# A change to a kernel

A Trainium2 kernel in raw Bass. Each change is traced through the code before it is run; then its result is given, and at the end why.

## The kernel

This version passes the check below.

~~~python
from contextlib import ExitStack
import concourse.bass as bass
from concourse import mybir
F32 = mybir.dt.float32
I32 = mybir.dt.int32
U8 = mybir.dt.uint8
ALU = mybir.AluOpType
ACT = mybir.ActivationFunctionType
P = 128
FIELDS = 32
QUADS = P // FIELDS
BATCH = 512
DIM = 256
CHUNKS = DIM // P
GROUPS = BATCH // QUADS
SLOTS = FIELDS // QUADS
H1 = 512
H2 = 256
N1 = H1 // P
N2 = H2 // P
DENSE = 16
ROW_BYTES = DIM * 4
BLOCK = 128
BLOCKS = BATCH // BLOCK
BLOCK_GROUPS = BLOCK // QUADS
HOTS = (0, 4, 4, 4)
HOT = max(HOTS)
HOT_CHUNKS = 8
HOT_BATCH = BATCH - BLOCK
UNIT = tuple((l, b) for b in range(BLOCKS - 1) for l in range(HOT - HOTS[b + 1], HOT))
UNITS = len(UNIT)
UNIT_STEPS = HOT_CHUNKS * CHUNKS
MASKS = 3
COLD = tuple(FIELDS - hot for hot in HOTS)
OWN = tuple(QUADS * cold for cold in COLD)
BLOCK_FETCHES = tuple(BLOCK_GROUPS - hot for hot in HOTS)
FIRST_FETCH = tuple(sum(BLOCK_FETCHES[:b]) for b in range(BLOCKS))
FETCHES = sum(BLOCK_FETCHES)
PAIRS = FETCHES // 2
RING = 24
PARTS = tuple((BLOCK_GROUPS * b + first, BLOCK_GROUPS * b + end) for b in range(BLOCKS)
              for first, end in (((0, 16), (16, 32)) if b < BLOCKS - 1 else
                                 ((0, 8), (8, 16), (16, 24), (24, 32))))
SET = 32
SETS = BLOCK // SET
FIRST_SET = len(PARTS) - SETS
HALF = FIELDS // 2
FOURS = HALF // QUADS
PACKED = FOURS + 1
MOVED = ((2, 11, 20, 0), (1, 7, 24, 1), (0, 3, 28, 2))
MOVED_ALONE = HALF - 1
MOVES = len(MOVED) + FOURS
SINGLE = (43, 83, 109)
SP_ROWS = 320
ACT_ROWS = P * len(SINGLE) - SP_ROWS
ACT_ROW_PAIRS = range(10, 42)
LOAD = 32
GATHERED = tuple(n for n in range(FETCHES) if n not in SINGLE)
FIRST_IDLE_PASSES = 26
IDLE_PASSES = 6
SET_AT = {52: 0, 54: 1}
def block_of(fetch):
    return max(b for b in range(BLOCKS) if fetch >= FIRST_FETCH[b])
def group_of(fetch):
    b = block_of(fetch)
    return BLOCK_GROUPS * b + fetch - FIRST_FETCH[b]
def groups_by(pair):
    fetch = 2 * pair + 2
    return group_of(fetch) if fetch < FETCHES else GROUPS
def last_pair(b):
    return (FIRST_FETCH[b] + BLOCK_FETCHES[b]) // 2 - 1
def dots_by_pair():
    at = {}
    for part, (_, end) in enumerate(PARTS[:-2]):
        ready = next(pair for pair in range(PAIRS) if groups_by(pair) >= end)
        if part >= FIRST_SET:
            first, pieces = ready + 1, ((0, 4), (4, 8))
        elif end == BLOCK_GROUPS * (BLOCKS - 1):
            first, pieces = ready + 2, ((0, 4), (4, 8))
        else:
            first, pieces = ready + 2, ((0, 2), (2, 4), (4, 6), (6, 8))
        for i, piece in enumerate(pieces):
            at.setdefault(first + i, []).append((part, piece))
    return at
DOTS_AT = dots_by_pair()
MOVE_AT = {22: 0, 36: 1, 47: 2}
def mlp_stages():
    at = {}
    for n in range(2 * N1):
        at.setdefault(24 + n, []).append(("h1", 0, n // 2, n % 2, 2))
    for m in range(N2):
        at.setdefault(33 + m, []).append(("h2", 0, m))
    at.setdefault(36, []).append(("y", 0))
    for n in range(N1):
        at.setdefault(38 + n, []).append(("h1", 1, n // 2, n % 2, 2))
    for m in range(2, N1):
        at.setdefault(41 + m, []).append(("h1", 1, m, 0, 1))
    for m in range(N2):
        at.setdefault(46, []).append(("h2", 1, m))
    at.setdefault(48, []).append(("y", 1))
    for m in range(N1):
        at.setdefault(48 + m, []).append(("h1", 2, m, 0, 1))
    for m in range(N2):
        at.setdefault(53, []).append(("h2", 2, m))
    at.setdefault(55, []).append(("y", 2))
    return at
MLP_AT = mlp_stages()
def lookups_by_pair():
    at = {}
    pair = 1
    for unit in range(UNITS):
        first = 0
        for steps in (5, 5, 6) if unit in (0, 1, 2, 7, 8, 9) else (4, 4, 4, 4):
            at[pair] = (unit, first, first + steps)
            first += steps
            pair += 1
    return at
LOOKUP_AT = lookups_by_pair()
UNIT_END = {unit: pair for pair, (unit, _, end) in LOOKUP_AT.items() if end == UNIT_STEPS}
FIRST_USE = {l: min(n for n, (table, _) in enumerate(UNIT) if table == l) for l, _ in UNIT}
UNIT_START = {unit: pair for pair, (unit, first, _) in LOOKUP_AT.items() if first == 0}
LOAD_AT = {1: ("table", 1, 0), 2: ("table", 1, 1), 4: ("table", 2, 0), 5: ("table", 2, 1), 6: ("ids", 1),
           7: ("table", 3, 0), 8: ("table", 3, 1), 9: ("ids", 2),
           **{10 + n: ("w1_packed", n) for n in range(PACKED)}, 16: ("w2",),
           **{24 + n: ("w1", n) for n in range(SLOTS)}}
def tower_kernel(nc, ids, single_ids, hot_ids, hot_tables, tables, dense, w1, w1_packed, w2, vectors, y):
    with ExitStack() as ctx:
        def sb(name, shape, dt=F32):
            return ctx.enter_context(nc.sbuf_tensor(name, shape, dt))
        def psum(name, shape):
            return ctx.enter_context(nc.psum_tensor(name, shape, F32))
        def sem(name):
            return ctx.enter_context(nc.semaphore(name))
        ids_sb = sb("ids_sb", [P, 2, FETCHES], I32)
        idx = sb("idx", [P, FETCHES], I32)
        ident = sb("ident", [P, P])
        rows = sb("rows", [P, RING, DIM])
        single_sb = sb("single_sb", [1, 2, SP_ROWS + ACT_ROWS], I32)
        row_at = sb("row_at", [1, SP_ROWS + ACT_ROWS], I32)
        single_rows = sb("single_rows", [P, len(SINGLE), DIM])
        hot_ids_sb = sb("hot_ids_sb", [P, BLOCKS - 1, HOT, BLOCK], I32)
        hot_number_i = sb("hot_number_i", [P, HOT_CHUNKS], I32)
        hot_number = sb("hot_number", [P, HOT_CHUNKS])
        hot_sb = sb("hot_sb", [P, HOT, HOT_CHUNKS, DIM])
        mask = sb("mask", [P, MASKS, HOT_CHUNKS, BLOCK])
        hot_xt = sb("hot_xt", [P, CHUNKS, HOT_BATCH, HOT])
        xt = sb("xt", [P, 2, CHUNKS, 2, QUADS, FIELDS])
        last_xt = sb("last_xt", [P, BLOCKS - 1, CHUNKS, HOT, QUADS, FIELDS])
        z = sb("z", [P, SLOTS, BATCH])
        z_alone = sb("z_alone", [P, BATCH - BLOCK])
        w1_sb = sb("w1_sb", [P, SLOTS, H1])
        w1_packed_sb = sb("w1_packed_sb", [P, PACKED, H1])
        w2_sb = sb("w2_sb", [P, N1, H2])
        vec_sb = sb("vec_sb", [P, N1 + 2 * N2])
        h1 = sb("h1", [P, N1, BLOCK])
        sums = sb("sums", [P, SETS, H1])
        adder = sb("adder", [P, SET])
        h2 = sb("h2", [P, N2, BLOCK])
        y_row = sb("y_row", [1, BATCH])
        single_u8 = single_rows[:].bitcast(U8)
        tables_u8 = tables.rearrange("r d -> (r d)").bitcast(U8)
        b1 = vec_sb[:, 0:N1]
        b2 = vec_sb[:, N1:N1 + N2]
        w3 = vec_sb[:, N1 + N2:N1 + 2 * N2]
        xt_ps = psum("xt_ps", [P, 2, CHUNKS, 2, P])
        gram_ps = psum("gram_ps", [P, 3, 16, FIELDS])
        hot_ps = psum("hot_ps", [P, 4, BLOCK])
        act_ps = psum("act_ps", [P, 4, BLOCK])
        dve_ps = psum("dve_ps", [P, 4, BLOCK])
        h1_ps = [act_ps[:, 0, :], dve_ps[:, 0, :], act_ps[:, 1, :], dve_ps[:, 1, :]]
        h2_ps = [act_ps[:, 2, :], dve_ps[:, 2, :]]
        y_ps = dve_ps[0:1, 3, :]
        hot_bank = hot_ps[:].rearrange("p a b -> p (a b)")
        last_banks = [gram_ps[:, n].rearrange("p a b -> p (a b)")[:, 0:H1 // 2]
                      for n in ((len(PARTS) - 2) % 3, (len(PARTS) - 3) % 3)]
        ids_loaded = sem("ids_loaded")
        single_loaded = sem("single_loaded")
        hot_ids_loaded = [sem(f"hot_ids_loaded_{n}") for n in range(BLOCKS - 1)]
        hot_loaded = [[sem(f"hot_loaded_{l}_{n}") for n in range(2)] for l in range(HOT)]
        dense_loaded = sem("dense_loaded")
        w1_loaded = sem("w1_loaded")
        w1_packed_loaded = sem("w1_packed_loaded")
        z_zeroed = sem("z_zeroed")
        dense_alone_loaded = sem("dense_alone_loaded")
        moved = [sem(f"moved_{b}") for b in range(BLOCKS - 1)]
        w2_loaded = sem("w2_loaded")
        vec_loaded = sem("vec_loaded")
        idx_ready = sem("idx_ready")
        row_summed = sem("row_summed")
        row_at_ready = sem("row_at_ready")
        ident_zeroed = sem("ident_zeroed")
        ident_ready = sem("ident_ready")
        numbered = sem("numbered")
        number_ready = sem("number_ready")
        mask_ready = sem("mask_ready")
        looked_up = sem("looked_up")
        hot_copied = sem("hot_copied")
        rows_landed = [sem(f"rows_landed_{n}") for n in range(RING)]
        single_landed = [sem(f"single_landed_{n}") for n in range(len(SINGLE))]
        transposed = sem("transposed")
        xt_ready = sem("xt_ready")
        xt_last_dve = sem("xt_last_dve")
        xt_last_act = sem("xt_last_act")
        hot_placed = sem("hot_placed")
        hot_placed_last = sem("hot_placed_last")
        gram_done = sem("gram_done")
        adder_ready = sem("adder_ready")
        set_done = sem("set_done")
        set_copied = sem("set_copied")
        last_set_done = sem("last_set_done")
        last_set_act = sem("last_set_act")
        last_set_dve = sem("last_set_dve")
        z_dve = sem("z_dve")
        z_act = sem("z_act")
        h1_done = sem("h1_done")
        h1_act = sem("h1_act")
        h1_dve = sem("h1_dve")
        h2_done = sem("h2_done")
        h2_act = sem("h2_act")
        h2_dve = sem("h2_dve")
        y_done = sem("y_done")
        y_copied = sem("y_copied")
        y_stored = sem("y_stored")
        z_by_quad = z[:].rearrange("p s (g q) -> p q g s", q=QUADS)
        def copy_dots(copy, quads, part, piece):
            first, end = PARTS[part]
            for q, jq in [(q, jq) for q in quads for jq in range(QUADS)][piece[0]:piece[1]]:
                if first < BLOCK_GROUPS * (BLOCKS - 1):
                    last = copy(
                        z_by_quad[FIELDS * jq:FIELDS * (jq + 1), q, first:end, :].rearrange(
                            "p g (h s) -> p g h s", s=FOURS),
                        gram_ps[FIELDS * q:FIELDS * (q + 1), part % 3, 0:end - first, :].rearrange(
                            "p g (h j s) -> p j g h s", j=QUADS, s=FOURS)[:, jq])
                    continue
                lo = 1 if jq == 0 else 0
                last = copy(
                    z_by_quad[FIELDS * jq:FIELDS * (jq + 1), q, first:end, lo:SLOTS],
                    gram_ps[FIELDS * q:FIELDS * (q + 1), part % 3, 0:end - first, SLOTS * jq + lo:SLOTS * (jq + 1)])
            return last
        def copy_own(copy, pair, places):
            bank = pair % 2
            if block_of(2 * pair) == 0:
                return copy(xt[:, bank, :, places].rearrange("p k l q f -> p (k l q f)"),
                            xt_ps[:, bank, :, places].rearrange("p k l r -> p (k l r)"))
            b = block_of(2 * pair)
            return copy(xt[:, bank, :, places].rearrange("p k l q f -> p (k l) q f")[:, :, :, 0:COLD[b]],
                        xt_ps[:, bank, :, places, 0:OWN[b]].rearrange("p k l (q f) -> p (k l) q f", q=QUADS))
        def copy_shared(copy, fetch, ps, chunks, count):
            b = block_of(fetch)
            field = fetch - FIRST_FETCH[b]
            to = last_xt[:, b - 1, chunks, 0:HOTS[b]].rearrange("p k g q f -> p k (g q) f")
            return copy(to[:, :, :, field:field + count].rearrange("p k s f -> p k f s"), ps)
        def place_hot(copy, pair):
            s = QUADS * group_of(2 * pair) - BLOCK
            b = block_of(2 * pair)
            return copy(xt[:, pair % 2].rearrange("p k l q f -> p k (l q) f")[:, :, :, COLD[b]:FIELDS],
                        hot_xt[:, :, s:s + 2 * QUADS, HOT - HOTS[b]:HOT])
        def place_hot_last(copy, b):
            s = BLOCK * b - QUADS * HOTS[b]
            return copy(last_xt[:, b - 1, :, 0:HOTS[b]].rearrange("p k g q f -> p k (g q) f")[:, :, :, COLD[b]:FIELDS],
                        hot_xt[:, :, s:s + QUADS * HOTS[b], HOT - HOTS[b]:HOT])
        def fetch_rows(engine, kind, lo, hi):
            _, starts = nc.values_load_multi_w_load_instructions(
                row_at[:, lo:hi], engines=[kind], min_val=0, max_val=(tables.shape[0] - 1) * ROW_BYTES,
                skip_runtime_bounds_check_because="each DMA checks its own address against the table's end")
            for n, start in enumerate(starts):
                at, p = divmod(lo + n, P)
                yield engine.dma_start(single_u8[p:p + 1, at, :], tables_u8[bass.ds(start, ROW_BYTES)]
                                       ).then_inc(single_landed[at], 16)
        block = ctx.enter_context(nc.Block())
        @block.sync
        def _(sp):
            sp.dma_start(ids_sb[:], ids).then_inc(ids_loaded, 16)
            sp.dma_start(single_sb[:], single_ids).then_inc(single_loaded, 16)
            sp.wait_ge(row_at_ready, 1)
            for lo in range(0, SP_ROWS, LOAD):
                for _ in fetch_rows(sp, mybir.EngineType.SP, lo, min(lo + LOAD, SP_ROWS)):
                    pass
            sp.wait_ge(y_copied, BLOCKS)
            sp.dma_start(y.rearrange("b o -> o b"), y_row[:]).then_inc(y_stored, 16)
            sp.wait_ge(y_stored, 16)
        @block.gpsimd
        def _(pool):
            nc.gpsimd.iota(hot_number_i[:], pattern=[[1, HOT_CHUNKS]], base=0,
                           channel_multiplier=HOT_CHUNKS).then_inc(numbered, 1)
            nc.gpsimd.memset(ident[:], 0.0).then_inc(ident_zeroed, 1)
            pool.wait_ge(ident_zeroed, 1)
            nc.gpsimd.affine_select(out=ident[:], in_=ident[:], compare_op=ALU.not_equal, fill=1.0,
                                    base=0, pattern=[[-1, P]], channel_multiplier=1).then_inc(ident_ready, 1)
            pool.wait_ge(idx_ready, 1)
            for n, fetch in enumerate(GATHERED):
                if n == RING:
                    pool.wait_ge(idx_ready, 2)
                if n >= RING:
                    pool.wait_ge(transposed, GATHERED[n - RING] + 1)
                pool.indirect_dma_start(rows[:, n % RING, :], None, tables,
                                        bass.IndirectOffsetOnAxis(idx[:, fetch:fetch + 1], 0)
                                        ).then_inc(rows_landed[n % RING], 16)
        @block.tensor
        def _(pe):
            def fetched(fetch):
                if fetch in SINGLE:
                    n = SINGLE.index(fetch)
                    pe.wait_ge(single_landed[n], 16 * P)
                    return single_rows[:, n, :]
                n = GATHERED.index(fetch)
                pe.wait_ge(rows_landed[n % RING], 16 * (n // RING + 1))
                return rows[:, n % RING, :]
            def transpose_fetch(fetch):
                x = fetched(fetch)
                for k in range(CHUNKS):
                    last = nc.tensor.transpose(xt_ps[:, fetch // 2 % 2, k, fetch % 2, :], x[:, P * k:P * (k + 1)],
                                               ident[:])
                last.then_inc(transposed, 1)
            def gram_group(g, group_xt):
                part = max(n for n in range(len(PARTS)) if g >= PARTS[n][0])
                at = g - PARTS[part][0]
                if at == 0 and part >= 3:
                    pe.wait_ge(z_dve, part - 2)
                    pe.wait_ge(z_act, part - 2)
                for k in range(CHUNKS):
                    for q in range(QUADS):
                        x = group_xt[:, k, q, :]
                        last = nc.tensor.matmul(gram_ps[FIELDS * q:FIELDS * (q + 1), part % 3, at, :],
                                                x, x, start=(k == 0), stop=(k == CHUNKS - 1))
                last.then_inc(gram_done, 1)
            def gram_fetch(fetch):
                gram_group(group_of(fetch), xt[:, fetch // 2 % 2, :, fetch % 2])
            def gram_last(b):
                pe.wait_ge(hot_placed_last, b)
                for n in range(HOTS[b]):
                    gram_group(BLOCK_GROUPS * (b + 1) - HOTS[b] + n, last_xt[:, b - 1, :, n])
            def wait_placed(pair):
                if block_of(2 * pair) > 0:
                    pe.wait_ge(hot_placed, pair - last_pair(0))
            def gram_pair(pair):
                pe.wait_ge(xt_ready, pair + 1)
                wait_placed(pair)
                for place in range(2):
                    gram_fetch(2 * pair + place)
                b = block_of(2 * pair)
                if b and pair == last_pair(b):
                    gram_last(b)
            def look_up(unit, first, end):
                l, b = UNIT[unit]
                for step in range(first, end):
                    k, c = divmod(step, HOT_CHUNKS)
                    if step == 0:
                        pe.wait_ge(mask_ready, unit + 1)
                        if unit:
                            pe.wait_ge(hot_copied, unit)
                    if unit == FIRST_USE[l] and k == 0 and c % (HOT_CHUNKS // 2) == 0:
                        pe.wait_ge(hot_loaded[l][2 * c // HOT_CHUNKS], 16)
                    last = nc.tensor.matmul(hot_ps[:, k, :], hot_sb[:, l, c, P * k:P * (k + 1)],
                                            mask[:, unit % MASKS, c, :],
                                            start=(c == 0), stop=(c == HOT_CHUNKS - 1))
                if end == UNIT_STEPS:
                    last.then_inc(looked_up, 1)
            def idle(passes):
                for _ in range(passes):
                    nc.tensor.transpose(hot_ps[:, 0, :], ident[:], ident[:])
            def h1_part(b, m, n, count):
                if n == 0:
                    if m == 0 and b:
                        pe.wait_ge(h2_act, b)
                    elif m == 1 and b:
                        pe.wait_ge(y_copied, b)
                    elif m >= 2:
                        pe.wait_ge(h1_dve if m % 2 else h1_act, 2 * b + 1)
                if n == 0 and m == 0:
                    parts = sum(end <= BLOCK_GROUPS * (b + 1) for _, end in PARTS)
                    pe.wait_ge(z_dve, parts)
                    pe.wait_ge(z_act, parts)
                    if b == 0:
                        pe.wait_ge(dense_alone_loaded, 16)
                        pe.wait_ge(w1_packed_loaded, 16 * PACKED)
                    pe.wait_ge(moved[b], 16 * MOVES)
                middle = PACKED - PACKED // count
                for s in range(middle * n, PACKED if n == count - 1 else middle):
                    samples = slice(BLOCK * b, BLOCK * (b + 1))
                    last = nc.tensor.matmul(h1_ps[m], w1_packed_sb[:, s, P * m:P * (m + 1)],
                                            z[:, FOURS + s, samples] if s < FOURS else z_alone[:, samples],
                                            start=(s == 0), stop=(s == PACKED - 1))
                if n == count - 1:
                    last.then_inc(h1_done, 1)
            def multiply_set(n, ps, features):
                if n == 0:
                    pe.wait_ge(dense_loaded, 16)
                    pe.wait_ge(w1_loaded, 16 * SLOTS)
                pe.wait_ge(z_dve, FIRST_SET + n + 1)
                pe.wait_ge(z_act, FIRST_SET + n + 1)
                first = BLOCK * (BLOCKS - 1) + SET * n
                for s in range(SLOTS):
                    q = s % QUADS
                    last = nc.tensor.matmul(ps[SET * q:SET * (q + 1), :], z[:, s, first:first + SET],
                                            w1_sb[:, s, features], start=(s < QUADS), stop=(s >= QUADS))
                return last
            def first_sets(n):
                if n:
                    pe.wait_ge(set_copied, n)
                multiply_set(n, hot_bank, slice(0, H1)).then_inc(set_done, 1)
            def add_set(n, m):
                return nc.tensor.matmul(h1_ps[m][:, SET * n:SET * (n + 1)], sums[:, n, P * m:P * (m + 1)], adder[:])
            def add_first_set(n):
                pe.wait_ge(h2_act, BLOCKS - 1)
                pe.wait_ge(y_copied, BLOCKS - 1)
                pe.wait_ge(adder_ready, 1)
                pe.wait_ge(set_copied, n + 1)
                for m in range(N1):
                    add_set(n, m)
            def h2_part(b, m):
                if b == 0:
                    pe.wait_ge(w2_loaded, 16)
                pe.wait_ge(h1_act, 2 * b + 2)
                for k in (0, 2, 1, 3):
                    if m == 0 and k % 2:
                        pe.wait_ge(h1_dve, 2 * b + k // 2 + 1)
                    last = nc.tensor.matmul(h2_ps[m], w2_sb[:, k, P * m:P * (m + 1)],
                                            h1[:, k, :], start=(k == 0), stop=(k == N1 - 1))
                last.then_inc(h2_done, 1)
            def y_all(b):
                if b == 0:
                    pe.wait_ge(vec_loaded, 16)
                pe.wait_ge(h2_dve, b + 1)
                for m in reversed(range(N2)):
                    if m == 0:
                        pe.wait_ge(h2_act, b + 1)
                    last = nc.tensor.matmul(y_ps, w3[:, m:m + 1], h2[:, m, :],
                                            start=(m == N2 - 1), stop=(m == 0))
                last.then_inc(y_done, 1)
            def mlp_at(pair):
                for kind, *what in MLP_AT.get(pair, ()):
                    if kind == "h1":
                        h1_part(*what)
                    elif kind == "h2":
                        h2_part(*what)
                    else:
                        y_all(*what)
            pe.wait_ge(ident_ready, 1)
            idle(FIRST_IDLE_PASSES)
            for place in range(2):
                transpose_fetch(place)
            for pair in range(1, PAIRS - 1):
                for place in range(2):
                    transpose_fetch(2 * pair + place)
                gram_pair(pair - 1)
                if pair in LOOKUP_AT:
                    look_up(*LOOKUP_AT[pair])
                mlp_at(pair)
                if pair in SET_AT:
                    first_sets(SET_AT[pair])
            gram_pair(PAIRS - 2)
            for n in range(len(SET_AT)):
                add_first_set(n)
            transpose_fetch(FETCHES - 2)
            pe.wait_ge(xt_ready, PAIRS)
            wait_placed(PAIRS - 1)
            gram_fetch(FETCHES - 2)
            idle(IDLE_PASSES)
            x = fetched(FETCHES - 1)
            for k in range(CHUNKS):
                last = nc.tensor.transpose(xt_ps[:, k, 0, 0, :], x[:, P * k:P * (k + 1)], ident[:])
            last.then_inc(transposed, 1)
            idle(IDLE_PASSES)
            pe.wait_ge(xt_last_dve, 1)
            pe.wait_ge(xt_last_act, 1)
            gram_fetch(FETCHES - 1)
            gram_last(BLOCKS - 1)
            first_sets(SETS - 2)
            for n, ps in enumerate(last_banks):
                multiply_set(SETS - 1, ps, slice(H1 // 2 * n, H1 // 2 * (n + 1))).then_inc(last_set_done, 1)
            add_first_set(SETS - 2)
            pe.wait_ge(last_set_dve, 1)
            add_set(SETS - 1, 0)
            pe.wait_ge(last_set_act, 1)
            add_set(SETS - 1, 2).then_inc(h1_done, 2)
            add_set(SETS - 1, 1)
            add_set(SETS - 1, 3).then_inc(h1_done, 2)
            b = BLOCKS - 1
            for m in range(N2):
                h2_part(b, m)
            y_all(b)
        def last_own(copy, k):
            return copy(xt[:, (PAIRS - 1) % 2, k, 1, :, 0:COLD[-1]],
                        xt_ps[:, k, 0, 0, 0:OWN[-1]].rearrange("p (q f) -> p q f", q=QUADS))
        def last_shared(copy, k):
            return copy_shared(copy, FETCHES - 1, xt_ps[:, k, 0:1, 0:1, OWN[-1]:P], slice(k, k + 1), 1)
        @block.vector
        def _(dve):
            dve.wait_ge(ids_loaded, 16)
            for lo, hi in ((0, RING + 1), (RING + 1, FETCHES)):
                nc.vector.tensor_tensor(idx[:, lo:hi], ids_sb[:, 0, lo:hi], ids_sb[:, 1, lo:hi],
                                        ALU.add).then_inc(idx_ready, 1)
            dve.wait_ge(single_loaded, 16)
            nc.vector.tensor_tensor(row_at[:], single_sb[:, 0, :], single_sb[:, 1, :],
                                    ALU.add).then_inc(row_summed, 1)
            dve.wait_ge(row_summed, 1)
            nc.vector.tensor_scalar(row_at[:], row_at[:], ROW_BYTES, None, ALU.mult).then_inc(row_at_ready, 1)
            nc.vector.memset(z_alone[:], 0.0).then_inc(z_zeroed, 1)
            dve.wait_ge(numbered, 1)
            nc.vector.tensor_copy(hot_number[:], hot_number_i[:]).then_inc(number_ready, 1)
            def make_mask(unit):
                l, b = UNIT[unit]
                if unit == 0:
                    dve.wait_ge(number_ready, 1)
                if unit == 0 or b != UNIT[unit - 1][1]:
                    dve.wait_ge(hot_ids_loaded[b], 16)
                if unit >= MASKS:
                    dve.wait_ge(looked_up, unit - MASKS + 1)
                for c in range(HOT_CHUNKS):
                    last = nc.vector.tensor_scalar(mask[:, unit % MASKS, c, :],
                                                   hot_ids_sb[:, b, l, :],
                                                   hot_number[:, c:c + 1], None, ALU.is_equal)
                last.then_inc(mask_ready, 1)
            def copy_pair(pair):
                dve.wait_ge(transposed, 2 * pair + 2)
                if block_of(2 * pair):
                    copy_shared(nc.vector.tensor_copy, 2 * pair, xt_ps[:, pair % 2, :, :, OWN[block_of(2 * pair)]:P],
                                slice(0, CHUNKS), 2)
                copy_own(nc.vector.tensor_copy, pair, slice(0, 2)).then_inc(xt_ready, 1)
            def dots(part, piece):
                dve.wait_ge(gram_done, PARTS[part][1])
                last = copy_dots(nc.vector.tensor_copy, (0, 1), part, piece)
                if piece[1] == 8:
                    last.then_inc(z_dve, 1)
            def h1_relu(b, m):
                dve.wait_ge(h1_done, N1 * b + m + 1)
                nc.vector.tensor_scalar(h1[:, m, :], h1_ps[m], b1[:, m:m + 1], 0.0,
                                        ALU.add, ALU.max).then_inc(h1_dve, 1)
            def h2_relu(b):
                dve.wait_ge(h2_done, N2 * b + 2)
                nc.vector.tensor_scalar(h2[:, 1, :], h2_ps[1], b2[:, 1:2], 0.0,
                                        ALU.add, ALU.max).then_inc(h2_dve, 1)
            def y_copy(b):
                dve.wait_ge(y_done, b + 1)
                nc.vector.tensor_copy(y_row[:, BLOCK * b:BLOCK * (b + 1)], y_ps).then_inc(y_copied, 1)
            def mlp_behind(pair):
                for kind, b, *what in MLP_AT.get(pair - 1, ()):
                    if kind == "h1" and what[0] % 2 and what[1] == what[2] - 1:
                        h1_relu(b, what[0])
                    elif kind == "h2" and what[0] == 1:
                        h2_relu(b)
                    elif kind == "y":
                        y_copy(b)
            for pair in range(PAIRS - 1):
                copy_pair(pair)
                if pair == 2:
                    dve.wait_ge(vec_loaded, 16)
                if pair == 0:
                    make_mask(0)
                    make_mask(1)
                for unit in range(2, UNITS):
                    if pair == UNIT_START[unit] - 2:
                        make_mask(unit)
                for part, piece in DOTS_AT.get(pair, ()):
                    dots(part, piece)
                mlp_behind(pair)
                if pair == UNIT_END[UNITS - 1]:
                    dve.wait_ge(ident_ready, 1)
                    for q in range(QUADS):
                        here = slice(SET * q, SET * (q + 1))
                        last = nc.vector.tensor_copy(adder[here, :], ident[here, here])
                    last.then_inc(adder_ready, 1)
            part = len(PARTS) - 1
            dots(part - 1, (0, 4))
            dve.wait_ge(transposed, FETCHES - 1)
            copy_shared(nc.vector.tensor_copy, FETCHES - 2, xt_ps[:, (PAIRS - 1) % 2, :, 0:1, OWN[-1]:P],
                        slice(0, CHUNKS), 1)
            copy_own(nc.vector.tensor_copy, PAIRS - 1, slice(0, 1)).then_inc(xt_ready, 1)
            dots(part - 1, (4, 8))
            dve.wait_ge(transposed, FETCHES)
            last_own(nc.vector.tensor_copy, 0)
            last_shared(nc.vector.tensor_copy, 0).then_inc(xt_last_dve, 1)
            dots(part, (0, 8))
            dve.wait_ge(last_set_done, 1)
            nc.vector.tensor_copy(sums[:, SETS - 1, 0:H1 // 2], last_banks[0]).then_inc(last_set_dve, 1)
            b = BLOCKS - 1
            dve.wait_ge(h1_done, N1 * BLOCKS)
            h1_relu(b, 1)
            h1_relu(b, 3)
            h2_relu(b)
            y_copy(b)
        @block.scalar
        def _(act):
            hot_by_row = hot_tables.rearrange("l (p c) d -> l p c d", c=HOT_CHUNKS)
            def load_table(l, n):
                half = slice(n * HOT_CHUNKS // 2, (n + 1) * HOT_CHUNKS // 2)
                act.dma_start(hot_sb[:, l, half, :], hot_by_row[l, :, half, :]).then_inc(hot_loaded[l][n], 16)
            def load_ids(b):
                act.dma_start(hot_ids_sb[:, b].rearrange("p l n -> p (l n)"),
                              hot_ids[b:b + 1, :].to_broadcast([P, HOT * BLOCK])
                              ).then_inc(hot_ids_loaded[b], 16)
            act.wait_ge(ids_loaded, 16)
            load_ids(0)
            act.wait_ge(rows_landed[0], 16)
            load_table(UNIT[0][0], 0)
            load_table(UNIT[0][0], 1)
            act.dma_start(vec_sb[:], vectors).then_inc(vec_loaded, 16)
            act.wait_ge(z_zeroed, 1)
            act.dma_start(z_alone[HALF:FIELDS, :], dense[0:DENSE, 0:BATCH - BLOCK]).then_inc(dense_alone_loaded, 16)
            act.dma_start(z[0:FIELDS, 0, BATCH - BLOCK:BATCH], dense[:, BATCH - BLOCK:BATCH]
                          ).then_inc(dense_loaded, 16)
            def move_dots(b):
                parts = sum(end <= BLOCK_GROUPS * (b + 1) for _, end in PARTS)
                act.wait_ge(z_dve, parts)
                act.wait_ge(z_act, parts)
                if b == 0:
                    act.wait_ge(z_zeroed, 1)
                samples = slice(BLOCK * b, BLOCK * (b + 1))
                for quad, rows_of, free, to in MOVED:
                    act.dma_start(z[FIELDS * to + free:FIELDS * to + free + rows_of, FOURS:SLOTS, samples],
                                  z[FIELDS * quad:FIELDS * quad + rows_of, 0:FOURS, samples]).then_inc(moved[b], 16)
                quad = QUADS - 1
                for s in range(FOURS):
                    act.dma_start(z_alone[FIELDS * s:FIELDS * s + MOVED_ALONE, samples],
                                  z[FIELDS * quad:FIELDS * quad + MOVED_ALONE, s, samples]).then_inc(moved[b], 16)
            def load_at(pair):
                if pair in LOAD_AT:
                    kind, *what = LOAD_AT[pair]
                    act.wait_ge(transposed, 2 * pair)
                    if kind == "table":
                        load_table(*what)
                    elif kind == "ids":
                        load_ids(*what)
                    elif kind == "w1_packed":
                        act.dma_start(w1_packed_sb[:, what[0], :], w1_packed[:, what[0], :]
                                      ).then_inc(w1_packed_loaded, 16)
                    elif kind == "w1":
                        act.dma_start(w1_sb[:, what[0], :], w1[:, what[0], :]).then_inc(w1_loaded, 16)
                    else:
                        act.dma_start(w2_sb[:], w2.rearrange("(k p) n -> p k n", p=P)).then_inc(w2_loaded, 16)
            def all_rows():
                for lo in range(SP_ROWS, SP_ROWS + ACT_ROWS, LOAD):
                    yield from fetch_rows(act, mybir.EngineType.Activation, lo,
                                          min(lo + LOAD, SP_ROWS + ACT_ROWS))
            rows_left = all_rows()
            def some_rows(pair):
                if pair in ACT_ROW_PAIRS:
                    if pair == ACT_ROW_PAIRS[0]:
                        act.wait_ge(row_at_ready, 1)
                    for _ in range(ACT_ROWS // len(ACT_ROW_PAIRS)):
                        next(rows_left)
            def copy_looked_up(unit):
                l, b = UNIT[unit]
                act.wait_ge(looked_up, unit + 1)
                nc.scalar.copy(hot_xt[:, :, BLOCK * b:BLOCK * (b + 1), l], hot_ps[:, 0:CHUNKS, :]
                               ).then_inc(hot_copied, 1)
            def copy_set(n):
                act.wait_ge(set_done, n + 1)
                nc.scalar.copy(sums[:, n, :], hot_bank).then_inc(set_copied, 1)
            def place(pair):
                if block_of(2 * pair):
                    act.wait_ge(hot_copied, sum(HOTS[:block_of(2 * pair) + 1]))
                    act.wait_ge(gram_done, groups_by(pair - 2))
                    place_hot(nc.scalar.copy, pair).then_inc(hot_placed, 1)
                    b = block_of(2 * pair)
                    if 2 * pair == FIRST_FETCH[b]:
                        place_hot_last(nc.scalar.copy, b).then_inc(hot_placed_last, 1)
            def dots(part, piece):
                act.wait_ge(gram_done, PARTS[part][1])
                last = copy_dots(nc.scalar.copy, (2, 3), part, piece)
                if piece[1] == 8:
                    last.then_inc(z_act, 1)
            def h1_relu(b, m, wait=True):
                if wait:
                    act.wait_ge(h1_done, N1 * b + m + 1)
                nc.scalar.activation(h1[:, m, :], h1_ps[m], ACT.Relu, bias=b1[:, m:m + 1]).then_inc(h1_act, 1)
            def h2_relu(b):
                act.wait_ge(h2_done, N2 * b + 1)
                nc.scalar.activation(h2[:, 0, :], h2_ps[0], ACT.Relu, bias=b2[:, 0:1]).then_inc(h2_act, 1)
            def mlp_behind(pair):
                for kind, b, *what in MLP_AT.get(pair - 1, ()):
                    if kind == "h1" and what[0] % 2 == 0 and what[1] == what[2] - 1:
                        h1_relu(b, what[0])
                    elif kind == "h2" and what[0] == 0:
                        h2_relu(b)
            for pair in range(PAIRS - 1):
                load_at(pair)
                if pair in MOVE_AT:
                    move_dots(MOVE_AT[pair])
                for unit in range(UNITS):
                    if UNIT_END[unit] == pair - 1:
                        copy_looked_up(unit)
                place(pair + 1)
                if pair == 2:
                    act.wait_ge(vec_loaded, 16)
                for part, piece in DOTS_AT.get(pair, ()):
                    dots(part, piece)
                mlp_behind(pair)
                if pair - 1 in SET_AT:
                    copy_set(SET_AT[pair - 1])
                some_rows(pair)
            part = len(PARTS) - 1
            dots(part - 1, (0, 8))
            act.wait_ge(transposed, FETCHES)
            last_own(nc.scalar.copy, 1)
            last_shared(nc.scalar.copy, 1).then_inc(xt_last_act, 1)
            dots(part, (0, 8))
            copy_set(SETS - 2)
            act.wait_ge(last_set_done, 2)
            nc.scalar.copy(sums[:, SETS - 1, H1 // 2:H1], last_banks[1]).then_inc(last_set_act, 1)
            b = BLOCKS - 1
            act.wait_ge(h1_done, N1 * b + N1 // 2)
            h1_relu(b, 0, False)
            h1_relu(b, 2, False)
            h2_relu(b)
def interaction_weights(w_top1, order):
    import numpy as np
    out = np.zeros((QUADS, FIELDS, SLOTS, w_top1.shape[1]), w_top1.dtype)
    number = np.zeros((FIELDS, FIELDS), np.int64)
    i, j = np.triu_indices(FIELDS, k=1)
    number[i, j] = number[j, i] = np.arange(len(i))
    out[j // SLOTS, i, j % SLOTS] = w_top1[number[order[i], order[j]]]
    out[0, :DENSE, 0] = w_top1[len(i):]
    return out.reshape(P, SLOTS, -1)
def packed_weights(w_top1, order):
    import numpy as np
    out = np.zeros((QUADS, FIELDS, PACKED, w_top1.shape[1]), w_top1.dtype)
    number = np.zeros((FIELDS, FIELDS), np.int64)
    i, j = np.triu_indices(FIELDS, k=1)
    number[i, j] = number[j, i] = np.arange(len(i))
    free = {quad: (to, first) for quad, _, first, to in MOVED}
    for a, b in zip(i, j):
        h, quad, s = b // HALF, b % HALF // FOURS, b % FOURS
        if h:
            at = (quad, a, s)
        elif quad in free:
            at = (free[quad][0], free[quad][1] + a, s)
        else:
            at = (s, a, FOURS)
        out[at] = w_top1[number[order[a], order[b]]]
    out[0, HALF:, FOURS] = w_top1[len(i):]
    return out.reshape(P, PACKED, -1)
def kernel(**inputs):
    import numpy as np
    import concourse.bacc as bacc
    from concourse.bass_utils import run_bass_kernel_spmd
    a = {name: np.asarray(x) for name, x in inputs.items()}
    tables = [a[f"tbl_{f}"] for f in range(FIELDS)]
    starts = np.cumsum([0] + [len(t) for t in tables[:-1]]).astype(np.int32)
    by_size = sorted(range(FIELDS), key=lambda f: len(tables[f]))
    order = np.array(sorted(by_size[HOT:]) + by_size[:HOT])
    sample = np.zeros((P, FETCHES), np.int64)
    field = np.zeros((P, FETCHES), np.int64)
    for fetch in range(FETCHES):
        b = block_of(fetch)
        width, own = COLD[b], OWN[b]
        sample[:own, fetch] = QUADS * group_of(fetch) + np.arange(own) // width
        field[:own, fetch] = order[np.arange(own) % width]
        sample[own:, fetch] = BLOCK * (b + 1) - (P - own) + np.arange(P - own)
        field[own:, fetch] = order[fetch - FIRST_FETCH[b]] if b else 0
    ids = np.stack([a["ids"][sample, field], starts[field]], axis=1)
    dense = np.zeros((FIELDS, BATCH), a["dense_ctx"].dtype)
    dense[:DENSE] = a["dense_ctx"].T
    arrays = {
        "ids": np.ascontiguousarray(ids),
        "single_ids": np.ascontiguousarray(ids[:, :, list(SINGLE)].transpose(1, 2, 0).reshape(1, 2, -1)),
        "hot_ids": np.ascontiguousarray(
            a["ids"][BLOCK:, order[FIELDS - HOT:]].reshape(BLOCKS - 1, BLOCK, HOT).transpose(0, 2, 1).reshape(BLOCKS - 1, -1)),
        "hot_tables": np.stack([np.concatenate([tables[f], np.zeros((P * HOT_CHUNKS - len(tables[f]), DIM),
                                                                    tables[f].dtype)]) for f in order[FIELDS - HOT:]]),
        "tables": np.concatenate(tables, axis=0),
        "dense": dense,
        "w1": interaction_weights(a["W_top1"], order),
        "w1_packed": packed_weights(a["W_top1"], order),
        "w2": np.ascontiguousarray(a["W_top2"]),
        "vectors": np.ascontiguousarray(np.concatenate(
            [a[n].reshape(-1, P) for n in ("b_top1", "b_top2", "W_top3")], axis=0).T),
    }
    nc = bacc.Bacc("TRN2", target_bir_lowering=False, num_devices=1)
    args = [nc.dram_tensor(name, x.shape, mybir.dt.from_np(x.dtype), kind="ExternalInput").ap()
            for name, x in arrays.items()]
    y = nc.dram_tensor("y", (BATCH, 1), F32, kind="ExternalOutput").ap()
    tower_kernel(nc, *args, y)
    run = run_bass_kernel_spmd(nc, [arrays], core_ids=[0])
    return run.results[0]["y"]
~~~

## The check

Each version is built for the chip and then run in the instruction-level simulator with its race detector on. The run must end, and the outputs must be finite and agree with the reference within bounds. A version can fail by a data race, a semaphore race, a deadlock, NaN or inf, wrong values, a read of memory that it has not written, or a refusal by the build. The simulator fills memory that was never written with NaN and refuses most reads of bytes that still belong to an earlier tile. The race detector takes semaphore waits and drains, with what follows from them, as order. Queue order serves between TensorE's matmuls and transposes, except in the row-tile case below; on another engine it does not order a compute instruction's write after an earlier compute instruction's read, whatever the distance. It also counts as data races, when nothing orders them, two engines on one PSUM bank and 32-partition quadrant, reads included; two matmuls from different row tiles of one tiling mode into one bank and quadrant; and two Pool instructions in which different Q7 cores both read or both write the same 16 partitions, the cores being counted from each operand's start partition. A wait on an engine's compute instruction covers its earlier compute instructions. Most reads of SBUF or PSUM bytes last written under another tensor's name are refused, padding included.

## Change 1, to the kernel above

~~~diff
--- before.py
+++ after.py
@@ -23,11 +23,11 @@
 BLOCK = 128
 BLOCKS = BATCH // BLOCK
 BLOCK_GROUPS = BLOCK // QUADS
-HOTS = (0, 4, 4, 4)
+HOTS = (0, 4, 6, 4)
 HOT = max(HOTS)
 HOT_CHUNKS = 8
 HOT_BATCH = BATCH - BLOCK
-UNIT = tuple((l, b) for b in range(BLOCKS - 1) for l in range(HOT - HOTS[b + 1], HOT))
+UNIT = tuple((l, b) for b in range(BLOCKS - 1) for l in reversed(range(HOT - HOTS[b + 1], HOT)))
 UNITS = len(UNIT)
 UNIT_STEPS = HOT_CHUNKS * CHUNKS
 MASKS = 3
@@ -58,7 +58,7 @@
 GATHERED = tuple(n for n in range(FETCHES) if n not in SINGLE)
 FIRST_IDLE_PASSES = 26
 IDLE_PASSES = 6
-SET_AT = {52: 0, 54: 1}
+SET_AT = {52: 0, 53: 1}
 def block_of(fetch):
     return max(b for b in range(BLOCKS) if fetch >= FIRST_FETCH[b])
 def group_of(fetch):
@@ -83,17 +83,15 @@
             at.setdefault(first + i, []).append((part, piece))
     return at
 DOTS_AT = dots_by_pair()
-MOVE_AT = {22: 0, 36: 1, 47: 2}
+MOVE_AT = {22: 0, 36: 1, 46: 2}
 def mlp_stages():
     at = {}
     for n in range(2 * N1):
-        at.setdefault(24 + n, []).append(("h1", 0, n // 2, n % 2, 2))
+        at.setdefault(29 + n, []).append(("h1", 0, n // 2, n % 2, 2))
     for m in range(N2):
-        at.setdefault(33 + m, []).append(("h2", 0, m))
-    at.setdefault(36, []).append(("y", 0))
-    for n in range(N1):
-        at.setdefault(38 + n, []).append(("h1", 1, n // 2, n % 2, 2))
-    for m in range(2, N1):
+        at.setdefault(38 + m, []).append(("h2", 0, m))
+    at.setdefault(41, []).append(("y", 0))
+    for m in range(N1):
         at.setdefault(41 + m, []).append(("h1", 1, m, 0, 1))
     for m in range(N2):
         at.setdefault(46, []).append(("h2", 1, m))
@@ -102,7 +100,7 @@
         at.setdefault(48 + m, []).append(("h1", 2, m, 0, 1))
     for m in range(N2):
         at.setdefault(53, []).append(("h2", 2, m))
-    at.setdefault(55, []).append(("y", 2))
+    at.setdefault(54, []).append(("y", 2))
     return at
 MLP_AT = mlp_stages()
 def lookups_by_pair():
@@ -110,7 +108,7 @@
     pair = 1
     for unit in range(UNITS):
         first = 0
-        for steps in (5, 5, 6) if unit in (0, 1, 2, 7, 8, 9) else (4, 4, 4, 4):
+        for steps in (5, 5, 6) if unit in (0, 1, 2, 4, 6, 8, 10, 11, 12) else (8, 8) if unit in (5, 7, 9) else (4, 4, 4, 4):
             at[pair] = (unit, first, first + steps)
             first += steps
             pair += 1
@@ -119,8 +117,9 @@
 UNIT_END = {unit: pair for pair, (unit, _, end) in LOOKUP_AT.items() if end == UNIT_STEPS}
 FIRST_USE = {l: min(n for n, (table, _) in enumerate(UNIT) if table == l) for l, _ in UNIT}
 UNIT_START = {unit: pair for pair, (unit, first, _) in LOOKUP_AT.items() if first == 0}
-LOAD_AT = {1: ("table", 1, 0), 2: ("table", 1, 1), 4: ("table", 2, 0), 5: ("table", 2, 1), 6: ("ids", 1),
-           7: ("table", 3, 0), 8: ("table", 3, 1), 9: ("ids", 2),
+LOAD_AT = {1: ("table", 4, 0), 2: ("table", 4, 1), 4: ("table", 3, 0), 5: ("table", 3, 1), 6: ("ids", 1),
+           7: ("table", 2, 0), 8: ("table", 2, 1), 9: ("ids", 2),
+           15: ("table", 1, 0), 17: ("table", 1, 1), 18: ("table", 0, 0), 19: ("table", 0, 1),
            **{10 + n: ("w1_packed", n) for n in range(PACKED)}, 16: ("w2",),
            **{24 + n: ("w1", n) for n in range(SLOTS)}}
 def tower_kernel(nc, ids, single_ids, hot_ids, hot_tables, tables, dense, w1, w1_packed, w2, vectors, y):
~~~

### Trace

1. The hunks.
- `HOTS = (0, 4, 6, 4)`: `HOT` = 6. This resizes `hot_ids_sb`, `hot_sb`, `hot_xt`, `last_xt`, `ids_sb` and `idx`, adds four `hot_loaded` semaphores and moves the fetch counts. `UNIT` runs `l` downward.
- `SET_AT`: set 1 at pair 53 (`hot_ps`, `set_done`, `set_copied`).
- `MOVE_AT`: block 2 at 46 (`moved[2]`, `z_dve`, `z_act`).
- `MLP_AT`: block 0 later, block 1 unsplit at 41..44, `y` 2 at 54 (`act_ps`, `dve_ps`).
- `LOOKUP_AT`: new step splits.
- `LOAD_AT`: tables 4, 3, 2, 1, 0.

2. Constants. `COLD` = (32, 28, 26, 28), `OWN` = (128, 112, 104, 112), `FIRST_FETCH` = (0, 32, 60, 86), `FETCHES` = 114, `PAIRS` = 57. `last_pair` = 15, 29, 42, 56. The pair loops end at 55. Units 0–3 use tables 5, 4, 3, 2; units 4–9 use 5..0; units 10–13 use 5, 4, 3, 2. Their pairs: 1–3, 4–6, 7–9, 10–13, 14–16, 17–18, 19–21, 22–23, 24–26, 27–28, 29–31, 32–34, 35–37, 38–41. `SINGLE` tops at 109 (pair 54), and its ACT rows are issued by pair 41.

3. Does SBUF hold it? Bytes per partition: rows 24576, single_rows 3072, hot_ids_sb 9216, hot_sb 49152, mask 12288, hot_xt 18432, xt 4096, last_xt 18432, z 16384, z_alone 1536, w1_sb 16384, w1_packed_sb 10240, w2_sb 4096, h1 2048, sums 8192, h2 1024, y_row 2048, single_sb 3072, row_at 1536; these make 205824. Add ids_sb 912, idx 456, ident 512, adder 128 and three of 32: 207928. The Trainium skill, "SBUF — State Buffer", gives about 208 KiB usable on trn2, 212992 bytes. About 5 KB remain for alignment over 26 tensors.

4. Host layout. `order` ends in `by_size[:6]`, so `l` = 0..5 is field 26 + l. Blocks 1 and 3 gather fields 0..27 and `place_hot` reads `hot_xt[..., HOT - HOTS[b]:HOT]` = 2:6 into columns 28:32; units with `l` 5..2 write exactly those. Block 2 reads 0:6 into 26:32, written by units 4–9. Slots 0 and 1 of blocks 1 and 3 are never written and never read. `copy_shared` for block 2 takes `OWN[2]:P` = 24 columns into `(g q)` = 6 × 4. The padding `P * HOT_CHUNKS - len(tables[f])` needs six tables of at most 1024 rows; the table sizes are left out of the printed inputs.

5. Is each table loaded before use, and waited for? Table 5 loads at the start through `UNIT[0][0]`. Table 4 (pairs 1, 2) is first used at 4, table 3 (4, 5) at 7, table 2 (7, 8) at 10, table 1 (15, 17) at 24, table 0 (18, 19) at 27. Keys 10–14, 16 and 24–31 do not collide with these. `hot_loaded[l][...]` is waited at steps 0 and 4 of `FIRST_USE[l]`, one DMA per semaphore.

6. Masks. `make_mask` falls at pairs 5, 8, 12, 15, 17, 20, 22, 25, 27, 30, 33, 36. `wait_ge(looked_up, unit - MASKS + 1)` needs unit − 3 finished: unit 6 at 17 needs the end at 13, unit 8 at 22 needs 18, unit 13 at 36 needs 31. All lie earlier. `hot_ids_loaded` 1 and 2 are issued at 6 and 9 and waited at 12 and 27. An (8, 8) split ends chunk 0's accumulation before chunk 1's `start`.

7. Are lookups copied before `place` needs them? `wait_ge(hot_copied, sum(HOTS[:b + 1]))` asks 4, 10, 14 at ACT pairs 15, 29, 42. Unit 3 is copied at 14. Unit 9 ends at 28 and is copied at 29, unit 13 ends at 41 and is copied at 42; in both, `copy_looked_up` stands above `place(pair + 1)`. The margin is zero, yet no cycle forms.

8. Columns 26:28 of `xt` change owner. At pair 31 ACT writes what DVE wrote at 29; `gram_done >= groups_by(29)` = 64 follows `gram_pair(29)`, which waited `xt_ready` 30. At pair 43 DVE writes what ACT wrote at 41; `transposed >= 88` comes after `gram_pair(41)`, which waited `hot_placed` 26.

9. `DOTS_AT`: parts 0–7 at 9–12, 17–20, 25–28, 31–34, 39–42, 44–45, 47–48, 51–52. `move_dots` needs 2, 4, 6 parts at 22, 36, 46; they finish at 20, 34, 45. `gram_group` needs `part - 2`: part 6 (PE 44) needs 4, part 8 (PE 52) needs 6, part 9 (`gram_pair(55)`) needs 7. Each count is reached earlier.

10. MLP, block 0 into block 1. h1 halves run at 29–36, the relus at 31, 33, 35, 37. h2 at 38 waits `h1_act` 2 and `h1_dve` 2. `y_all(0)` at 41 waits `h2_dve` 1 and `h2_act` 1, then `h1_part(1, 0)` writes `act_ps` behind `h2_act` 1 and `moved[1]`. Can `h1_part(1, 1)` at 42 write `dve_ps` while `y_ps` is read? `pe.wait_ge(y_copied, b)` holds it; DVE's pair 42 needs only `transposed` 86 and `gram_done` 80 before `y_copy(0)`. m = 2 and 3 wait `h1_act` 3 (ACT 42) and `h1_dve` 3 (DVE 43). h2 at 46 needs the relus of 44 and 45.

11. Block 2 and the sets. `h1_part(2, 0)` at 48 waits `moved[2]` from 46. `first_sets(0)` at 52 needs z count 7 (48); the last ACT read of `hot_ps`, unit 13, is covered by `hot_placed`. `first_sets(1)` at 53 waits `set_copied` 1 and z count 8 (52). At ACT 53, `place(54)` needs `gram_done` 116 from `gram_pair(52)`, ahead of the set on PE, then `copy_set(0)` runs. `y_all(2)` at 54 needs the relus of pair 54: DVE needs `transposed` 110, ACT needs `gram_done` 118, both raised earlier in PE's pair 54. `y_copy(2)` falls at 55, the last trip, so `y_copied` reaches 3.

12. Tail parity. `PAIRS - 1` is now 56, bank 0. `transpose_fetch(112)` writes `xt_ps[:, 0]` after `xt_ready` 56, which covers pair 54's read. The final transposes into both banks follow `xt_ready` 57. `place(56)` waits `gram_done` 120, the end of pair 54's reads of `xt[:, 0]`; `hot_placed` counts pairs 16..56 = 41 = 56 − 15. The `idle` writes to `hot_ps` follow `set_copied` 2 in `add_first_set(1)`. The adder is built at DVE pair 41.

13. Weighing. No wait lacks its increment, and no changed access lacks an order on the printed lines. Two points stay open: the unseen table sizes of step 4 and the narrow space of step 3, each of which would stop the version before it runs. The riskiest new access is the `dve_ps` write of `h1_part(1, 1)` one pair after `y_all(0)`, closed by `pe.wait_ge(y_copied, b)`. The version is expected to pass.

Verdict before the run: it passes the check (chance of passing: 77 in 100).

### Result

The version passed the check. It also gave the right result on a Trainium2 chip.

## Why change 1 passed

A near version deadlocked:

~~~text
DeadlockException: Deadlock detected!
simulate(): machine quiescent with 54 timeline(s) still parked — deadlock:
  core 0 I-1026: parked on SemWait { wait: SyncWait { sync_type: semaphore, id: 186, ant_name: Some("y_copied"), wait_mode: sem_ge_imm, wait_value: Some(4), wait_reg: None }, receive_overhead_ns: 0 }
  core 0 I-1232: parked on SemWait { wait: SyncWait { sync_type: semaphore, id: 164, ant_name: Some("transposed"), wait_mode: sem_ge_imm, wait_value: Some(31), wait_reg: None }, receive_overhead_ns: 8 }
[cut]
~~~

From that version to this one:

~~~diff
--- before.py
+++ after.py
@@ -28,5 +28,5 @@
 HOT_CHUNKS = 8
 HOT_BATCH = BATCH - BLOCK
-UNIT = tuple((l, b) for b in range(BLOCKS - 1) for l in range(HOT - HOTS[b + 1], HOT))
+UNIT = tuple((l, b) for b in range(BLOCKS - 1) for l in reversed(range(HOT - HOTS[b + 1], HOT)))
 UNITS = len(UNIT)
 UNIT_STEPS = HOT_CHUNKS * CHUNKS
@@ -118,7 +118,7 @@
 FIRST_USE = {l: min(n for n, (table, _) in enumerate(UNIT) if table == l) for l, _ in UNIT}
 UNIT_START = {unit: pair for pair, (unit, first, _) in LOOKUP_AT.items() if first == 0}
-LOAD_AT = {1: ("table", 3, 0), 2: ("table", 3, 1), 4: ("table", 4, 0), 5: ("table", 4, 1), 6: ("ids", 1),
-           7: ("table", 5, 0), 8: ("table", 5, 1), 9: ("ids", 2),
-           15: ("table", 0, 0), 17: ("table", 0, 1), 18: ("table", 1, 0), 19: ("table", 1, 1),
+LOAD_AT = {1: ("table", 4, 0), 2: ("table", 4, 1), 4: ("table", 3, 0), 5: ("table", 3, 1), 6: ("ids", 1),
+           7: ("table", 2, 0), 8: ("table", 2, 1), 9: ("ids", 2),
+           15: ("table", 1, 0), 17: ("table", 1, 1), 18: ("table", 0, 0), 19: ("table", 0, 1),
            **{10 + n: ("w1_packed", n) for n in range(PACKED)}, 16: ("w2",),
            **{24 + n: ("w1", n) for n in range(SLOTS)}}
~~~

The coupling that failed in the near version is between a hot table's load on ACT and its first lookup on PE. The rule comes from the code. `load_at(pair)` issues a half only after `act.wait_ge(transposed, 2 * pair)`. PE, inside `look_up`, blocks on `hot_loaded[l][2 * c // HOT_CHUNKS]` at steps 0 and 4 of `FIRST_USE[l]`. A half scheduled more than one pair after its first use can therefore never be issued.

In the near version `UNIT` ascends, so unit 4 (pairs 14–16) is table 0, loaded at 15 and 17. PE's pair 14 raises `transposed` to 30 and runs steps 0–4. Step 4 waits for the second half, which needs `transposed` 34. By the code, ACT parks even earlier, in `place(16)`, on `gram_done` 30, while PE has given 28.

The message agrees. I-1232 waits for `transposed` 31, a value that only Pool's `GATHERED[n - RING] + 1` takes, so the count stopped at 30. I-1026 waits for `y_copied` 4, the value of SP's wait before the store. The PE and ACT lines are cut.

With `reversed(range(...))`, unit 4 uses table 5, loaded at the start through `UNIT[0][0]`. Tables 1 and 0 load at 15, 17 and at 18, 19, and are first used at 24 and 27.

The trace in hindsight. Step 5 decided it: it set every table's load pairs against its first use under the reversed `UNIT`, and the near version deadlocked at that place. Step 13 named the `dve_ps` write of `h1_part(1, 1)` as the riskiest access. That write is closed by `y_copied`, but the only failure a run shows is the load order; a version without that wait is not run. Step 4 rested on left-out table sizes, and step 3 on the approximate usable SBUF figure. The build, the pass and the right result on the chip settle both doubts: the six tables fit 1024 rows, and 207928 bytes fit.

To carry over. When a change reorders lookup units or reschedules loads that the issuing engine gates on the consumer's progress (`transposed >= 2 * pair`), compare each load's gate value, the second half included, with the count the consumer has reached when it first waits for that load.
